# A change to a kernel

A Trainium2 kernel in raw Bass. Each change is traced through the code before it is run; then its result is given, and at the end why.

## The inputs

From the reference program:

~~~python
kernel_name = 'mk_prb_d1_jaxref_r4_0bb327'
_drawn_inputs = setup_inputs
def setup_inputs(seed: int=0):
    np.random.seed(seed)
    _w = jnp.asarray
    def _L0_attn_setup():
        import jax, jax.numpy as jnp
        import numpy as np
        H = 16
        SEG = 512
        DIL = 8
        BLOCK_M = 64
        key = jax.random.key(seed)
        k1, k2, k3 = jax.random.split(key, 3)
        B, M, D = (2, 2048, 256)
        x = jax.random.normal(k1, (B, M, D), dtype=jnp.float32)
        Wqkv = jax.random.normal(k2, (3 * D, D), dtype=jnp.float32) * 0.02
        Wout = jax.random.normal(k3, (D, D), dtype=jnp.float32) * 0.02
        return {'x': x, 'Wqkv': Wqkv, 'Wout': Wout}
    _L0_attn_in = _L0_attn_setup()
    def _L0_ffn_setup():
        import jax, jax.numpy as jnp
        import numpy as np
        HIDDEN = 256
        INTER = 1024
        key = jax.random.key(seed)
        k1, k2, k3, k4, k5 = jax.random.split(key, 5)
        hidden_states = jax.random.normal(k1, (4, 512, HIDDEN), dtype=jnp.float32)
        W1 = jax.random.normal(k2, (HIDDEN, INTER), dtype=jnp.float32) * (1.0 / np.sqrt(HIDDEN))
        b1 = jax.random.normal(k3, (INTER,), dtype=jnp.float32) * 0.02
        W2 = jax.random.normal(k4, (INTER, HIDDEN), dtype=jnp.float32) * (1.0 / np.sqrt(INTER))
        b2 = jax.random.normal(k5, (HIDDEN,), dtype=jnp.float32) * 0.02
        return {'hidden_states': hidden_states, 'W1': W1, 'b1': b1, 'W2': W2, 'b2': b2}
    _L0_ffn_in = _L0_ffn_setup()
    _d = {'L0_attn_x': _L0_attn_in['x'], 'L0_attn_Wqkv': _L0_attn_in['Wqkv'], 'L0_attn_Wout': _L0_attn_in['Wout'], 'L0_ffn_W1': _L0_ffn_in['W1'], 'L0_ffn_b1': _L0_ffn_in['b1'], 'L0_ffn_W2': _L0_ffn_in['W2'], 'L0_ffn_b2': _L0_ffn_in['b2']}
    _x0 = _d['L0_attn_x']
    _d['L0_attn_x'] = jax.random.normal(jax.random.fold_in(jax.random.key(seed), 1), (16, 1024, 256), dtype=_x0.dtype)
    del _x0
    return _d
def setup_inputs(seed=0):
    import zlib
    import numpy as np
    out = dict(_drawn_inputs(seed))
    spreads = {}
    factors = {'L0_attn_Wqkv': 5.357, 'L0_attn_Wout': 5.332, 'L0_ffn_b1': 4.93, 'L0_ffn_b2': 3.541}
    for name, (base, spread) in spreads.items():
        noise = np.random.default_rng([zlib.crc32(name.encode()), seed]).standard_normal(out[name].shape)
        drawn = base * np.exp(spread * noise) if base else spread * noise
        out[name] = jnp.asarray(drawn.astype(out[name].dtype))
    for name, factor in factors.items():
        out[name] = (out[name] * factor).astype(out[name].dtype)
    return out
~~~

## The kernel

This version passes the check below. Parts that the changes do not touch are left out, as marked.

~~~python
from contextlib import ExitStack
import concourse.bass as bass
from concourse import mybir
F32 = mybir.dt.float32
F32R = mybir.dt.float32r
ALU = mybir.AluOpType
ACT = mybir.ActivationFunctionType
AX = mybir.AxisListType
P = 128
H = 16
HD = 16
SEG = 512
DIL = 8
BLOCK_M = 64
KEYS = SEG // DIL
T = SEG // P
NB = SEG // BLOCK_M
PB = P // NB
PAIRS = H // 2
PW = 2 * HD
PR = 3 * PW
QUADS = 2
D = H * HD
DH = D // P
EPS = 1e-5
GUARD = 1e-10
def ln_attention_ffn(nc, x, wq_t, wkv_t, wout_t, w1, b1, w2, b2, out):
    NSEG = x.shape[0] * x.shape[1] // SEG
    INTER = w1.shape[1]
    NH = INTER // P
    SCALE = float(HD) ** -0.5
    HBUF = 4
    LAG = 2
    EARLY = 6
    YB = 2
    PAIR_ORDER = [half * (PAIRS // 2) + j for j in range(PAIRS // 2) for half in range(DH)]
    Q_PACKED = 16 * 3
    K_PACKED = 16 * 3
    assert D == 256 and x.shape[2] == D and NSEG % 2 == 0 and NH == PAIRS and 2 * KEYS == P
    assert T == 4 and PB * NB == P
    x_rows = x.rearrange("b (s p t) d -> (b s) p t d", p=P, t=T)
    x_key_rows = x.rearrange("b (k i) d -> (b k) i d", i=DIL)[:, 0]
    out_rows = out.rearrange("b (s p t) d -> (b s) p t d", p=P, t=T)
    with ExitStack() as ctx:
        def sb(name, shape, dt):
            return ctx.enter_context(nc.sbuf_tensor(name, shape, dt))
        def sem(name):
            return ctx.enter_context(nc.semaphore(name))
# ... lines 49 to 59 left out
        w2s = [sb(f"w2_{n}", [P, NH, D], F32R) for n in ("hi", "lo")]
# ... lines 61 to 71 left out
        q_part = [sb(f"q_{n}", [P, DH, SEG], F32R) for n in ("hi", "lo")]
# ... lines 73 to 76 left out
        k_part = [sb(f"k_{n}", [P, DH, P], F32R) for n in ("hi", "lo")]
        k_pack = sb("k_pack", [P, PAIRS // 2, DH, P], F32R)
        k_dram = nc.dram_tensor("k_dram", [2, PAIRS // 2, PW, DH * P], F32).ap()
        s_max = sb("s_max", [P, PAIRS, NB], F32)
        w_exp = sb("w_exp", [P, PAIRS, SEG], F32)
# ... lines 82 to 85 left out
        den_dram = nc.dram_tensor("den_dram", [P // PW, 2, QUADS, SEG], F32).ap()
        rden_dram = nc.dram_tensor("rden_dram", [P // PW, 2, QUADS, SEG], F32).ap()
# ... lines 88 to 93 left out
        w2_raw = w_exp[:].rearrange("p a b -> p (a b)")[:, DH * INTER:].rearrange("p (c n) -> p c n", c=NH)
# ... lines 95 to 97 left out
        def bank(name):
            return ctx.enter_context(nc.psum_tensor(name, [P, SEG], F32))
        misc_banks = ctx.enter_context(nc.psum_tensor("misc", [P, 2, SEG], F32))
        misc = [misc_banks[:, i] for i in range(2)]
        h_bank = [bank(f"h_bank{i}") for i in range(2)]
        s_banks = ctx.enter_context(nc.psum_tensor("s_banks", [P, 2, SEG], F32))
        s_bank = [s_banks[:, i] for i in range(2)]
        pv_banks = [misc_banks, s_banks]
        y_bank = [bank(f"y_bank{i}") for i in range(YB)]
        def key_banks(s):
            return (s_bank[0], s_bank[1]) if isinstance(s, int) and s == -2 else (misc[1], misc[0])
# ... lines 109 to 124 left out
        w1_lo = [sem(f"w1_lo{i}") for i in range(2)]
        w2_hi = [sem(f"w2_hi{i}") for i in range(2)]
        w2_lo = [sem(f"w2_lo{i}") for i in range(2)]
# ... lines 128 to 137 left out
        xn_ready = sem("xn_ready")
# ... lines 139 to 151 left out
        q_lo = sem("q_lo")
        pair_packed = [sem(f"pair_packed{j}") for j in range(PAIRS // 2)]
        k_out = sem("k_out")
        k_packed = sem("k_packed")
        v_ready = sem("v_ready")
        k_hi = sem("k_hi")
        k_lo = sem("k_lo")
        s_psum = sem("s_psum")
        max_ready = sem("max_ready")
        s_shifted = sem("s_shifted")
# ... lines 162 to 173 left out
        att_lo = sem("att_lo")
        h_psum = sem("h_psum")
        h_ready = sem("h_ready")
        h_hi = sem("h_hi")
        h_lo = sem("h_lo")
        h_used = sem("h_used")
        y_psum = sem("y_psum")
        y_ready = sem("y_ready")
        y_stored = [sem(f"y_stored{i}") for i in range(2)]
        def query_banks(s):
            return y_bank if isinstance(s, int) and s == -2 else h_bank
        def past(count):
            return max(count, 0) if isinstance(count, int) else count
        def iterations(eng, first_step, lead_step, step):
            def fixed(s):
                step(s, s % 2, s >= 0, 0 <= s + 1 < NSEG, s + 2 < NSEG, s + 3 < NSEG)
            first_step()
            lead_step()
            for s in range(2):
                fixed(s)
            with eng.Fori(1, NSEG // 2 - 2) as half:
                step(half * 2, 0, True, True, True, True)
                step(half * 2 + 1, 1, True, True, True, True)
            for s in range(NSEG - 4, NSEG):
                fixed(s)
        def tiles(par):
            return T + 1 - par
        def tile_steps(s, ffn):
            if isinstance(s, int) and s == -1:
                return {i: i for i in range(LAG, EARLY)}, {i: i - LAG for i in range(LAG, EARLY)}
            if isinstance(s, int) and s == 0:
                return {LAG + 2 + i: EARLY + LAG + i for i in range(NH - EARLY - LAG)}, \
                       {LAG + 2 + i: EARLY - LAG + i for i in range(NH - EARLY)}
            if not ffn:
                return {}, {}
            return {i: i for i in range(LAG, NH)}, {i: i - LAG for i in range(LAG, NH)}
        def tail_tiles(s, attention):
            if isinstance(s, int) and s < 0:
                return 0, [(0, 1), (EARLY, EARLY + 1)][s + 2]
            return s + 1, (0, 1) if attention else ()
        def w1_half(tile, half):
            return tile[:, :, half * (INTER // 2):(half + 1) * (INTER // 2)]
        def w2_half(tile, half):
            return tile[:, half * (NH // 2):(half + 1) * (NH // 2)]
        def f32(tile):
            return tile.bitcast(F32)
        block = ctx.enter_context(nc.Block())
        @block.sync
        def _(sp):
            def load_x(seg, par):
                sp.dma_start(x_raw[:, par], x_rows[seg]).then_inc(x_loaded[par], 16)
            def load_keys(seg):
                sp.dma_start(x_keys[:], x_key_rows[bass.ds(seg * KEYS, P)]).then_inc(x_keys_loaded, 16)
            def first_step():
# ... lines 228 to 231 left out
                sp.dma_start(w1_raw, w1.rearrange("(c p) n -> p c n", p=P)).then_inc(w1_loaded, 16)
                sp.dma_start(w2_raw, w2.rearrange("(c p) n -> p c n", p=P)).then_inc(w2_loaded, 16)
                load_x(1, 1)
                sp.dma_start(b1_cols[:], b1).then_inc(const_loaded, 16)
                sp.dma_start(b2_rows[:], b2.partition_broadcast(P)).then_inc(const_loaded, 16)
                wout_heads = wout_t.rearrange("(c j a d) n -> c a j d n", c=DH, a=2, d=HD)
                for c in range(DH):
                    for a in range(2):
                        sp.dma_start(wout_raw[a::2, c], wout_heads[c, a]).then_inc(wout_loaded, 16)
                keys_to_dram(-2)
                pack(-2, 0)
                pack_keys(-2)
                for j in range(1, PAIRS // 2):
                    pack(-2, j)
            def keys_to_dram(s):
                sp.wait_ge(k_hi, s + 3)
                sp.dma_start(k_dram[0].rearrange("j d n -> (j d) n"),
                             f32(k_part[0][:]).rearrange("p c n -> p (c n)")).then_inc(k_out, 16)
                sp.wait_ge(k_lo, s + 3)
                sp.dma_start(k_dram[1].rearrange("j d n -> (j d) n"),
                             f32(k_part[1][:]).rearrange("p c n -> p (c n)")).then_inc(k_out, 16)
            def pack_keys(s):
                sp.wait_ge(k_out, (s + 3) * 32)
                for r, part in enumerate((0, 0, 1)):
                    sp.dma_start(f32(k_pack[PW * r:PW * (r + 1)]).rearrange("d j c n -> d j (c n)"),
                                 k_dram[part].rearrange("j d n -> d j n")).then_inc(k_packed, 16)
            def pack(s, j):
                if j == 0:
                    sp.wait_ge(q_hi, (s + 3) * DH)
                    sp.wait_ge(q_lo, (s + 3) * DH)
                for r, part in enumerate((0, 1, 0)):
                    sp.dma_start(f32(q_pack[PW * r:PW * (r + 1), j::PAIRS // 2, :]),
                                 f32(q_part[part][PW * j:PW * (j + 1)])).then_inc(pair_packed[j], 16)
            def den_to_dram(s):
                sp.wait_ge(num_den_ready, (s + 1) * QUADS)
                for a in range(2):
                    sp.dma_start(den_dram[:, a], num_den[1 - a::PW, :, a]).then_inc(den_out, 16)
            def den_spread(s):
                sp.wait_ge(den_out, (s + 1) * 32)
                sp.dma_start(den[:], den_dram.rearrange("j a q (c n) -> (j a q c) n", c=P // H)).then_inc(den_in, 16)
                sp.dma_start(num_den[1::2, :, 0], num_den[1::2, :, 1]).then_inc(num_merged, 16)
            def rden_to_dram(s):
                sp.wait_ge(rden_ready, s + 1)
                sp.dma_start(rden_dram.rearrange("j a q (c n) -> (j a q c) n", c=P // H), rden[:]).then_inc(rden_out, 16)
            def rden_spread(s):
                sp.wait_ge(rden_out, (s + 1) * 16)
                for j in range(P // PW):
                    sp.dma_start(rden_rows[PW * j:PW * (j + 1)].rearrange("p q n -> p (q n)"),
                                 rden_dram[j].rearrange("a q n -> a (q n)").unsqueeze(0).to_broadcast([HD, 2, QUADS * SEG])
                                 ).then_inc(rden_rows_in, 16)
            def lead_step():
                sp.wait_ge(k_packed, K_PACKED)
                keys_to_dram(-1)
                sp.wait_ge(x_b2_ready, 1)
                sp.wait_ge(xn_ready, 1)
                load_x(2, 0)
                sp.wait_ge(xn_keys_ready, 2)
                load_keys(2)
                sp.wait_ge(s_psum, PAIRS)
                pack_keys(-1)
                pack(-1, 0)
                den_to_dram(0)
                pack(-1, 1)
                den_spread(0)
                pack(-1, 2)
                pack(-1, 3)
            def step(s, par, ffn, attention, norm, load):
                if ffn:
                    rden_to_dram(s)
                if isinstance(s, int) and s == 0:
                    rden_spread(s)
                if load:
                    sp.wait_ge(x_b2_ready, s + 2)
                    sp.wait_ge(xn_ready, s + 2)
                    load_x(s + 3, 1 - par)
                if load and par == 1:
                    sp.wait_ge(xn_keys_ready, s + 3)
                    load_keys(s + 3)
                if ffn and not (isinstance(s, int) and s == 0):
                    rden_spread(s)
                if norm:
# ... lines 313 to 335 left out
        def _(pool):
# ... lines 337 to 342 left out
            def inverse_deviation(s, par):
                pool.wait_ge(stats_ready, s + 1)
                pool.wait_ge(xn_ready, past(s))
                pool.wait_ge(consts_made, 3)
                w = tiles(par)
                pool.tensor_tensor(var_eps[:, 0:w], mean_var[:, 0:w, 1], eps[:, 0:w], ALU.add).then_inc(var_ready, 1)
                pool.wait_ge(var_ready, s + 1)
                pool.tensor_tensor(rstd[:, 0:w], var_eps[:, 0:w], minus_half[:, 0:w],
                                   ALU.pow).then_inc(rstd_ready, 1)
            def hidden_lo(s, i):
                n = s * NH + i
                pool.wait_ge(h_ready, n + 1)
                pool.wait_ge(h_hi, n + 1)
                pool.wait_ge(h_used, past(n - HBUF + 1))
                pool.tensor_tensor(h_part[1][:, i % HBUF], h_full[:, i % HBUF], f32(h_part[0][:, i % HBUF]),
                                   ALU.subtract).then_inc(h_lo, 1)
            def attention_out(s, quad):
                pool.wait_ge(rden_rows_in, (s + 1) * 64)
                pool.wait_ge(num_merged, (s + 1) * 16)
                pool.wait_ge(att_hi, past((s - 1) * QUADS + quad + 1))
                pool.tensor_tensor(att[:, quad], num_den[:, quad, 0], rden_rows[:, quad], ALU.mult).then_inc(att_ready, 1)
            def attention_lo(s, quad, par):
                pool.wait_ge(att_ready, s * QUADS + quad + 1)
                pool.wait_ge(att_hi, s * QUADS + quad + 1)
                pool.tensor_tensor(att_part[1][:, par, quad], att[:, quad], f32(att_part[0][:, par, quad]),
                                   ALU.subtract).then_inc(att_lo, 1)
            def residual(s, par):
                if isinstance(s, int) and s == -1:
                    pool.wait_ge(const_loaded, 32)
                pool.wait_ge(x_loaded[1 - par], (s + par) * 8 + 16)
                pool.wait_ge(y_ready, past(s * YB))
                pool.tensor_tensor(x_b2[:, 1 - par], x_raw[:, 1 - par],
                                   b2_rows[:].unsqueeze(1).to_broadcast([P, T, D]), ALU.add).then_inc(x_b2_ready, 1)
            def step(s, par, ffn, attention, norm, load):
                first, _ = tile_steps(s, ffn)
                for i in range(LAG, NH):
                    if i in first:
                        hidden_lo(past(s), first[i])
                    if i == 2 and attention:
                        residual(s, par)
# ... lines 383 to 388 left out
                for i in tail:
                    hidden_lo(segment, i)
                if load:
                    inverse_deviation(s + 3, 1 - par)
            def first_step():
                inverse_deviation(0, 0)
                for half in range(2):
                    pool.wait_ge(w1_hi[half], 1)
                    pool.tensor_tensor(w1_half(w1s[1], half), w1_half(w1_raw, half), f32(w1_half(w1s[0], half)),
                                       ALU.subtract).then_inc(w1_lo[half], 1)
                pool.wait_ge(w2_hi[0], 1)
                pool.tensor_tensor(w2_half(w2s[1], 0), w2_half(w2_raw, 0), f32(w2_half(w2s[0], 0)),
                                   ALU.subtract).then_inc(w2_lo[0], 1)
                inverse_deviation(1, 1)
                for i in range(LAG):
                    hidden_lo(0, i)
            def lead_step():
                hidden_lo(0, 2)
                hidden_lo(0, 3)
                residual(-1, 1)
                hidden_lo(0, 4)
                hidden_lo(0, 5)
                inverse_deviation(2, 0)
                hidden_lo(0, EARLY)
                hidden_lo(0, EARLY + 1)
            iterations(pool, first_step, lead_step, step)
        @block.scalar
        def _(act):
            def weight_hi(raw, hi, loaded, count, done):
                act.wait_ge(loaded, count)
                act.copy(hi, raw).then_inc(done, 1)
            def hidden(s, i):
                n = s * NH + i
                if isinstance(n, int) and n == 0:
                    act.wait_ge(const_loaded, 32)
                act.wait_ge(h_psum, n + 1)
                act.wait_ge(h_lo, past(n - HBUF + 1))
                act.wait_ge(h_used, past(n - HBUF + 1))
                act.activation(h_part[0][:, i % HBUF], h_bank[i % 2][:], ACT.Relu,
                               bias=b1_cols[:, i:i + 1]).then_inc(h_hi, 1)
                act.activation(h_full[:, i % HBUF], h_bank[i % 2][:], ACT.Relu,
                               bias=b1_cols[:, i:i + 1]).then_inc(h_ready, 1)
            def exponential(s, n):
                pair = PAIR_ORDER[n]
                act.wait_ge(s_shifted, (s + 1) * PAIRS + n + 1)
                act.activation(w_exp[:, pair], w_exp[:, pair], ACT.Exp).then_inc(w_ready, 1)
            def attention_hi(s, quad, par):
                act.wait_ge(att_ready, s * QUADS + quad + 1)
                act.wait_ge(y_psum, past((s - 1) * YB))
                act.copy(att_part[0][:, par, quad], att[:, quad]).then_inc(att_hi, 1)
            def attention_drain(s, quad):
                n = (s + 1) * QUADS + quad + 1
                act.wait_ge(pv_psum, n)
                act.wait_ge(att_ready, past(n - QUADS))
                act.copy(num_den[:, quad], pv_banks[quad][:]).then_inc(num_den_ready, 1)
            def keys_hi(s):
                act.wait_ge(xkey_psum, s + 4)
                act.wait_ge(kv_psum, past(s + 2))
                act.copy(xkey[0][:].rearrange("p c k -> p (c k)"),
                         key_banks(s)[0][:, 0:DH * P]).then_inc(xkey_hi, 2)
            def transposed_hi(s, par):
                act.wait_ge(h_psum, past((s + 1) * NH))
                for c in range(DH):
                    act.wait_ge(xt_psum, (s + 2) * DH + c + 1)
                    act.copy(xt[0][:, par, c], misc[c][:]).then_inc(xt_hi, 1)
            def queries_hi(s, m):
                act.wait_ge(q_psum, (s + 2) * DH + m + 1)
                act.copy(q_part[0][:, m], query_banks(s)[m][:]).then_inc(q_hi, 1)
            def pair_keys_hi(s, par):
                act.wait_ge(k_ready, s + 3)
                act.copy(k_part[0][:], k_full[:, par]).then_inc(k_hi, 1)
            def first_step():
                weight_hi(wkv_raw, wkv[0][:], wkv_loaded, 16, wkv_hi)
                weight_hi(wq_raw, wq[0][:], wq_loaded, 16, wq_hi)
                keys_hi(-2)
                weight_hi(w1_half(w1_raw, 0), w1_half(w1s[0], 0), w1_loaded, 16, w1_hi[0])
                transposed_hi(-2, 0)
                weight_hi(w1_half(w1_raw, 1), w1_half(w1s[0], 1), w1_loaded, 16, w1_hi[1])
                weight_hi(w2_half(w2_raw, 0), w2_half(w2s[0], 0), w2_loaded, 16, w2_hi[0])
                queries_hi(-2, 0)
                pair_keys_hi(-2, 0)
                queries_hi(-2, 1)
                weight_hi(w2_half(w2_raw, 1), w2_half(w2s[0], 1), w2_loaded, 16, w2_hi[1])
                for i in range(LAG):
                    hidden(0, i)
                act.wait_ge(k_out, 32)
                pair_keys_hi(-1, 1)
            def lead_step():
                hidden(0, 2)
                hidden(0, 3)
                exponential(-1, 0)
                exponential(-1, 1)
                transposed_hi(-1, 1)
                exponential(-1, 2)
                hidden(0, 4)
                exponential(-1, 3)
                hidden(0, 5)
                exponential(-1, 4)
                exponential(-1, 5)
                act.wait_ge(pair_packed[3], Q_PACKED)
                queries_hi(-1, 0)
                exponential(-1, 6)
                queries_hi(-1, 1)
                exponential(-1, 7)
                attention_drain(-1, 0)
                attention_drain(-1, 1)
                hidden(0, EARLY)
                hidden(0, EARLY + 1)
                weight_hi(wout_raw, wout[0][:], wout_loaded, 64, wout_hi)
            def step(s, par, ffn, attention, norm, load):
                first, _ = tile_steps(s, ffn)
                for i in range(LAG, NH - 1):
                    if i == 3 and norm and par == 0:
                        keys_hi(s)
                    if attention:
                        exponential(s, i - LAG)
                    if i in first:
                        hidden(past(s), first[i])
                if ffn and not attention:
                    for quad in range(QUADS):
# ... lines 509 to 511 left out
                if NH - 1 in first:
                    hidden(s, NH - 1)
                if attention:
                    exponential(s, PAIRS - 3)
# ... lines 516 to 536 left out
        def _(dve):
            def weight_lo(raw, hi, lo, hi_made, done):
                dve.wait_ge(hi_made, 1)
                dve.tensor_tensor(lo[:], raw, f32(hi[:]), ALU.subtract).then_inc(done, 1)
# ... lines 541 to 547 left out
            dve.wait_ge(k_mask_psum, 1)
            dve.tensor_copy(k_mask[:], s_bank[1][:, 0:P]).then_inc(masks_made, 1)
            def statistics(s, par):
                dve.wait_ge(x_loaded[par], (s - par) * 8 + 16)
                for t in range(T):
                    op = dve.bn_stats(stats[:, t], x_raw[:, par, t])
                if par == 0:
                    dve.wait_ge(x_keys_loaded, s * 8 + 16)
                    op = dve.bn_stats(stats[:, T], x_keys[:])
                op.then_inc(stats_part, 1)
            def mean_variance(s, par):
                for t in range(tiles(par)):
                    op = dve.bn_aggr(mean_var[:, t], stats[:, t])
                op.then_inc(stats_ready, 1)
            def statistics_done(s):
                dve.wait_ge(stats_part, s + 1)
                dve.wait_ge(var_ready, past(s))
            def normalise_keys(s):
                dve.wait_ge(stats_ready, s + 1)
                dve.wait_ge(rstd_ready, s + 1)
                dve.wait_ge(xkey_psum, past(s))
                dve.tensor_scalar(xn_keys[:], x_keys[:], mean_var[:, T, 0:1], rstd[:, T:T + 1],
                                  ALU.subtract, ALU.mult).then_inc(xn_keys_ready, 2)
            def keys_lo(s):
                dve.wait_ge(xkey_hi, s + 4)
                dve.tensor_tensor(xkey[1][:].rearrange("p c k -> p (c k)"), key_banks(s)[0][:, 0:DH * P],
                                  f32(xkey[0][:]).rearrange("p c k -> p (c k)"),
                                  ALU.subtract).then_inc(xkey_lo, 2)
            def drain_kv(s):
                dve.wait_ge(kv_psum, s + 4)
                dve.tensor_copy(kv[:], key_banks(s)[1][:]).then_inc(kv_ready, 2)
            def mask_k(s):
                dve.wait_ge(kt_psum, s + 4)
                kt = key_banks(s)[0][:, 0:DH * P].rearrange("p (c s k) -> p c s k", c=DH, s=2)
                for seg in range(2):
                    dve.tensor_tensor(k_full[:, seg].rearrange("p c (a k) -> p c a k", a=2),
                                      kt[:, :, seg].unsqueeze(2).to_broadcast([P, DH, 2, KEYS]),
                                      k_mask[:].rearrange("p (a k) -> p a k", a=2).unsqueeze(1).to_broadcast(
                                          [P, DH, 2, KEYS]), ALU.mult).then_inc(k_ready, 1)
            def normalise(s, par):
                dve.wait_ge(stats_ready, s + 1)
                dve.wait_ge(rstd_ready, s + 1)
                dve.wait_ge(xt_psum, past(s * DH))
                for t in range(T):
                    op = dve.tensor_scalar(xn[:, t], x_raw[:, par, t], mean_var[:, t, 0:1], rstd[:, t:t + 1],
                                           ALU.subtract, ALU.mult)
                    if isinstance(s, int) and s == 0 and t < T - 1:
                        op.then_inc(xn_part, 1)
                op.then_inc(xn_ready, 1)
            def shift_scores(s, n):
                pair = PAIR_ORDER[n]
                ps = s_bank[n % 2].rearrange("p (t n i) -> p t n i", t=T, n=NB)
                dve.wait_ge(s_psum, (s + 1) * PAIRS + n + 1)
                dve.tensor_reduce(s_max[:, pair], ps.rearrange("p t n i -> p n t i"), AX.XY,
                                  ALU.max).then_inc(max_ready, 1)
                if n == 0:
                    dve.wait_ge(pv_psum, past((s + 1) * QUADS))
                dve.wait_ge(max_ready, (s + 1) * PAIRS + n + 1)
                top = s_max[:, pair].unsqueeze(1).unsqueeze(3).to_broadcast([P, T, NB, PB])
                dve.tensor_tensor(w_exp[:, pair].rearrange("p (t n i) -> p t n i", t=T, n=NB), ps, top,
                                  ALU.subtract).then_inc(s_shifted, 1)
            def invert_den(s):
                dve.wait_ge(den_in, (s + 1) * 16)
                dve.tensor_scalar(den[:], den[:], GUARD, None, ALU.add).then_inc(den_guarded, 1)
                dve.wait_ge(den_guarded, s + 1)
                dve.wait_ge(rden_out, past(s * 16))
                dve.reciprocal(rden[:], den[:]).then_inc(rden_ready, 1)
# ... lines 615 to 627 left out
            def transposed_lo(s, par):
                for c in range(DH):
                    dve.wait_ge(xt_hi, (s + 2) * DH + c + 1)
                    dve.tensor_tensor(xt[1][:, par, c], misc[c][:], f32(xt[0][:, par, c]),
                                      ALU.subtract).then_inc(xt_lo, 1)
            def keys_projected_lo(s, par):
                dve.wait_ge(k_hi, s + 3)
                dve.tensor_tensor(k_part[1][:], k_full[:, par], f32(k_part[0][:]), ALU.subtract).then_inc(k_lo, 1)
            def queries_lo(s, m):
                dve.wait_ge(q_hi, (s + 2) * DH + m + 1)
                dve.tensor_tensor(q_part[1][:, m], query_banks(s)[m][:], f32(q_part[0][:, m]),
                                  ALU.subtract).then_inc(q_lo, 1)
            def pair_values(s, par):
                dve.wait_ge(kv_ready, s + 3)
                dve.wait_ge(pv_psum, past((s + 1) * QUADS))
                for a in range(2):
                    dve.tensor_copy(
                        v[a * KEYS:(a + 1) * KEYS, par].rearrange("p n (d a) -> p n d a", a=2)[:, :, :, a],
                        kv[par * KEYS:(par + 1) * KEYS, D:].rearrange("p (n a d) -> p n a d", a=2, d=HD)[:, :, a, :]
                    ).then_inc(v_ready, 1)
# ... lines 648 to 687 left out
            def first_step():
                statistics(0, 0)
                statistics_done(0)
                mean_variance(0, 0)
                weight_lo(wkv_raw, wkv[0], wkv[1], wkv_hi, wkv_lo)
                normalise_keys(0)
                normalise(0, 0)
                keys_lo(-2)
                weight_lo(wq_raw, wq[0], wq[1], wq_hi, wq_lo)
                transposed_lo(-2, 0)
                drain_kv(-2)
                mask_k(-2)
                queries_lo(-2, 0)
                keys_projected_lo(-2, 0)
                queries_lo(-2, 1)
                statistics(1, 1)
                statistics_done(1)
                mean_variance(1, 1)
                pair_values(-2, 0)
                weight_lo(w2_half(w2_raw, 1), w2_half(w2s[0], 1), w2_half(w2s[1], 1), w2_hi[1], w2_lo[1])
                dve.wait_ge(k_out, 32)
                keys_projected_lo(-1, 1)
                normalise(1, 1)
            def lead_step():
                for n in range(PAIRS):
                    if n == 1:
                        dve.wait_ge(w2_lo[0], 1)
                    if n == 4:
                        transposed_lo(-1, 1)
                    shift_scores(-1, n)
                    if n == 6:
                        queries_lo(-1, 0)
                queries_lo(-1, 1)
                statistics(2, 0)
                statistics_done(2)
                mean_variance(2, 0)
                pair_values(-1, 1)
                weight_lo(wout_raw, wout[0], wout[1], wout_hi, wout_lo)
            iterations(dve, first_step, lead_step, step)
        @block.tensor
        def _(pe):
            def three_products(ps, pairs, start, stop, alone=True):
                for c, (stationary, moving) in enumerate(pairs):
                    for n, (a, b) in enumerate(((0, 0), (0, 1), (1, 0))):
                        mm = pe.matmul(ps, stationary[a], moving[b], start=start and c == 0 and n == 0,
                                       stop=stop and c == len(pairs) - 1 and n == 2, skip_group_check=not alone)
                return mm
            def first_product(s, i, par, attention=True):
                n = s * NH + i
                if isinstance(s, int) and s == 0 and i % (NH // 2) == 0:
                    pe.wait_ge(w1_lo[i // (NH // 2)], 1)
                if isinstance(n, int) and n in (EARLY, EARLY + 1):
                    pe.wait_ge(q_lo, 2 * DH)
                elif i < 2 and attention:
                    pe.wait_ge(q_lo, (s + 1) * DH + i + 1)
                elif i >= 2:
                    pe.wait_ge(h_ready, n - 1)
                three_products(h_bank[i % 2][:],
                               [([w[:, c, i * P:(i + 1) * P] for w in w1s], [x_[:, par, c] for x_ in xt])
                                for c in range(DH)], True, True).then_inc(h_psum, 1)
            def second_product(s, i, tokens=range(T)):
                n = s * NH + i
                if isinstance(s, int) and s == 0 and i % (NH // 2) == 0:
                    pe.wait_ge(w2_lo[i // (NH // 2)], 1)
                if isinstance(s, int) and s == 0 and i == 0:
                    pe.wait_ge(q_lo, DH)
                if 0 in tokens:
                    pe.wait_ge(h_hi, n + 1)
                    pe.wait_ge(h_lo, n + 1)
                for t in tokens:
                    if i == 0 and t % 2 == 0:
                        pe.wait_ge(y_ready, past((s - 1) * YB + t // 2 + 1))
                    mm = three_products(y_bank[t // 2][:, (t % 2) * D:(t % 2 + 1) * D],
                                        [([h[:, i % HBUF, t * P:(t + 1) * P] for h in h_part],
                                          [w[:, i, :] for w in w2s])], i == 0 and t % 2 == 0, False, alone=False)
                if T - 1 in tokens:
                    mm.then_inc(h_used, 1)
            def output_product(s, par):
                pe.wait_ge(att_hi, (s + 1) * QUADS)
                pe.wait_ge(att_lo, (s + 1) * QUADS)
                if isinstance(s, int) and s == 0:
                    pe.wait_ge(wout_lo, 1)
                for t in range(T):
                    mm = three_products(y_bank[t // 2][:, (t % 2) * D:(t % 2 + 1) * D],
                                        [([a[:, par, m, t * P:(t + 1) * P] for a in att_part],
                                          [w[:, m, :] for w in wout]) for m in range(DH)],
                                        False, t % 2 == 1, alone=False)
                    if t % 2 == 1:
                        mm.then_inc(y_psum, 1)
            def scores(s, n):
                pair = PAIR_ORDER[n]
                if n % 2 == 0:
                    pe.wait_ge(pair_packed[n // 2], (s + 2) * Q_PACKED)
                if n == 0:
                    pe.wait_ge(num_den_ready, past((s + 1) * QUADS))
                    pe.wait_ge(k_packed, (s + 2) * K_PACKED)
                pe.wait_ge(s_shifted, past((s + 1) * PAIRS + n - 1))
                pe.matmul(s_bank[n % 2], k_pack[0:PR, pair % (PAIRS // 2), pair // (PAIRS // 2)], q_pack[0:PR, pair], start=True,
                          stop=True).then_inc(s_psum, 1)
            def transpose_x(s, par):
                if isinstance(s, int) and s == -2:
                    for t in range(T):
                        if t < T - 1:
                            pe.wait_ge(xn_part, t + 1)
                        else:
                            pe.wait_ge(xn_ready, 1)
                        for c in range(DH):
                            mm = pe.transpose(misc[c][:, t * P:(t + 1) * P], xn[:, t, c * P:(c + 1) * P], identity[:])
                            if t == T - 1:
                                mm.then_inc(xt_psum, 1)
                    return
                pe.wait_ge(xn_ready, s + 3)
                pe.wait_ge(num_den_ready, past((s + 1) * QUADS))
                if par == 0 and not (isinstance(s, int) and s == -2):
                    pe.wait_ge(kv_ready, s + 4)
                    pe.wait_ge(k_ready, s + 4)
                for c in range(DH):
                    for t in range(T):
                        mm = pe.transpose(misc[c][:, t * P:(t + 1) * P], xn[:, t, c * P:(c + 1) * P], identity[:])
                    mm.then_inc(xt_psum, 1)
            def transpose_keys(s):
                pe.wait_ge(xn_keys_ready, s + 4)
                pe.wait_ge(num_den_ready, past((s + 1) * QUADS))
                for c in range(DH):
                    mm = pe.transpose(key_banks(s)[0][:, c * P:(c + 1) * P], xn_keys[:, c * P:(c + 1) * P], identity[:])
                mm.then_inc(xkey_psum, 2)
            def keys_values(s):
                if isinstance(s, int) and s == -2:
                    pe.wait_ge(wkv_lo, 1)
                pe.wait_ge(xkey_hi, s + 4)
                pe.wait_ge(xkey_lo, s + 4)
                pe.wait_ge(num_den_ready, past((s + 1) * QUADS))
                three_products(key_banks(s)[1][:], [([k[:, c] for k in xkey], [w[:, c] for w in wkv]) for c in range(DH)],
                               True, True).then_inc(kv_psum, 2)
            def transpose_k(s):
                pe.wait_ge(kv_ready, s + 4)
                for m in range(DH):
                    mm = pe.transpose(key_banks(s)[0][:, m * P:(m + 1) * P], kv[:, m * P:(m + 1) * P], identity[:])
                mm.then_inc(kt_psum, 2)
            def queries(s, par, m):
                if isinstance(s, int) and s == -2:
                    pe.wait_ge(wq_lo, 1)
                pe.wait_ge(xt_hi, (s + 3) * DH)
                pe.wait_ge(xt_lo, (s + 3) * DH)
                if isinstance(s, int) and s == -1:
                    pe.wait_ge(h_ready, EARLY)
                elif not (isinstance(s, int) and s == -2):
                    pe.wait_ge(h_ready, past(s * NH + NH - 1 + m))
                three_products(query_banks(s)[m][:], [([w[:, c, m * P:(m + 1) * P] for w in wq],
                                               [x_[:, par, c] for x_ in xt]) for c in range(DH)],
                               True, True).then_inc(q_psum, 1)
            def weighted_values_waits(s, norm):
                pe.wait_ge(v_ready, (s + 2) * 2)
                pe.wait_ge(w_ready, (s + 2) * PAIRS)
                if norm:
                    pe.wait_ge(xt_lo, (s + 3) * DH)
            def weighted_values(s, quad, par):
                for j in range(PAIRS // QUADS):
                    pair = quad * (PAIRS // QUADS) + j
                    for a in range(2):
                        rows = slice(a * KEYS, (a + 1) * KEYS)
                        mm = pe.matmul(pv_banks[quad][PW * j:PW * (j + 1), a], v[rows, 1 - par, pair], w_exp[rows, pair],
                                       start=True, stop=True)
                mm.then_inc(pv_psum, 1)
            def step(s, par, ffn, attention, norm, load):
                first, second = tile_steps(s, ffn)
# ... lines 854 to 882 left out
                if ffn:
                    second_product(s, NH - 1, range(T - 1, T))
                if attention:
                    weighted_values(s, 0, par)
                    weighted_values(s, 1, par)
                segment, tail = tail_tiles(s, attention)
                for i in tail:
                    first_product(segment, i, 1 - par if attention else par, norm)
                if ffn:
                    output_product(s, par)
            pe.wait_ge(consts_made, 3)
            pe.wait_ge(masks_made, 2)
            pe.transpose(s_bank[1][:, 0:P], k_mask_t[:], identity[:]).then_inc(k_mask_psum, 1)
            def first_step():
                transpose_keys(-2)
                transpose_x(-2, 0)
                keys_values(-2)
                queries(-2, 0, 0)
                transpose_k(-2)
                queries(-2, 0, 1)
                for i in range(LAG):
                    first_product(0, i, 0, False)
            def lead_step():
                first_product(0, 2, 0)
                first_product(0, 3, 0)
                second_product(0, 0)
                scores(-1, 0)
                scores(-1, 1)
                second_product(0, 1)
                transpose_x(-1, 1)
                scores(-1, 2)
                first_product(0, 4, 0)
                scores(-1, 3)
                second_product(0, 2)
                scores(-1, 4)
                first_product(0, 5, 0)
                scores(-1, 5)
                second_product(0, 3)
                queries(-1, 1, 0)
                scores(-1, 6)
                queries(-1, 1, 1)
                scores(-1, 7)
                weighted_values_waits(-1, True)
                weighted_values(-1, 0, 1)
                weighted_values(-1, 1, 1)
                first_product(0, EARLY, 0)
                first_product(0, EARLY + 1, 0)
            iterations(pe, first_step, lead_step, step)
def kernel(L0_attn_x, L0_attn_Wqkv, L0_attn_Wout, L0_ffn_W1, L0_ffn_b1, L0_ffn_W2, L0_ffn_b2):
    import numpy as np
    import concourse.bacc as bacc
# ... lines 934 to 947 left out
    args = [nc.dram_tensor(name, a.shape, mybir.dt.from_np(a.dtype), kind="ExternalInput").ap()
            for name, a in arrays.items()]
    out = nc.dram_tensor("out", arrays["x"].shape, F32, kind="ExternalOutput").ap()
# ... lines 951 to 954 left out
~~~

## The check

Each version is built for the chip and then run in the instruction-level simulator with its race detector on. The run must end, and the outputs must be finite and agree with the reference within bounds. A version can fail by a data race, a semaphore race, a deadlock, NaN or inf, wrong values, a read of memory that it has not written, or a refusal by the build. The simulator fills memory that was never written with NaN and refuses most reads of bytes that still belong to an earlier tile. The race detector takes semaphore waits and drains, with what follows from them, as order. Queue order serves between TensorE's matmuls and transposes, except in the row-tile case below; on another engine it does not order a compute instruction's write after an earlier compute instruction's read, whatever the distance. It also counts as data races, when nothing orders them, two engines on one PSUM bank and 32-partition quadrant, reads included; two matmuls from different row tiles of one tiling mode into one bank and quadrant; and two Pool instructions in which different Q7 cores both read or both write the same 16 partitions, the cores being counted from each operand's start partition. A wait on an engine's compute instruction covers its earlier compute instructions. Most reads of SBUF or PSUM bytes last written under another tensor's name are refused, padding included.

## Change 1, to the kernel above

~~~diff
--- before.py
+++ after.py
@@ -31,7 +31,7 @@
     SCALE = float(HD) ** -0.5
     HBUF = 4
     LAG = 2
-    EARLY = 6
+    EARLY = 5
     YB = 2
     PAIR_ORDER = [half * (PAIRS // 2) + j for j in range(PAIRS // 2) for half in range(DH)]
     Q_PACKED = 16 * 3
@@ -180,6 +180,12 @@
         y_psum = sem("y_psum")
         y_ready = sem("y_ready")
         y_stored = [sem(f"y_stored{i}") for i in range(2)]
+        def pair_order(s):
+            return range(PAIRS) if isinstance(s, int) and s == -1 else PAIR_ORDER
+        def score_bank(s, n):
+            if isinstance(s, int) and s == -1 and n in (2, 3):
+                return misc[n % 2]
+            return s_bank[n % 2]
         def query_banks(s):
             return y_bank if isinstance(s, int) and s == -2 else h_bank
         def past(count):
@@ -238,11 +244,6 @@
                 for c in range(DH):
                     for a in range(2):
                         sp.dma_start(wout_raw[a::2, c], wout_heads[c, a]).then_inc(wout_loaded, 16)
-                keys_to_dram(-2)
-                pack(-2, 0)
-                pack_keys(-2)
-                for j in range(1, PAIRS // 2):
-                    pack(-2, j)
             def keys_to_dram(s):
                 sp.wait_ge(k_hi, s + 3)
                 sp.dma_start(k_dram[0].rearrange("j d n -> (j d) n"),
@@ -251,7 +252,7 @@
                 sp.dma_start(k_dram[1].rearrange("j d n -> (j d) n"),
                              f32(k_part[1][:]).rearrange("p c n -> p (c n)")).then_inc(k_out, 16)
             def pack_keys(s):
-                sp.wait_ge(k_out, (s + 3) * 32)
+                sp.wait_ge(k_out, (s + 2) * 32)
                 for r, part in enumerate((0, 0, 1)):
                     sp.dma_start(f32(k_pack[PW * r:PW * (r + 1)]).rearrange("d j c n -> d j (c n)"),
                                  k_dram[part].rearrange("j d n -> d j n")).then_inc(k_packed, 16)
@@ -280,14 +281,12 @@
                                  rden_dram[j].rearrange("a q n -> a (q n)").unsqueeze(0).to_broadcast([HD, 2, QUADS * SEG])
                                  ).then_inc(rden_rows_in, 16)
             def lead_step():
-                sp.wait_ge(k_packed, K_PACKED)
-                keys_to_dram(-1)
                 sp.wait_ge(x_b2_ready, 1)
                 sp.wait_ge(xn_ready, 1)
                 load_x(2, 0)
                 sp.wait_ge(xn_keys_ready, 2)
                 load_keys(2)
-                sp.wait_ge(s_psum, PAIRS)
+                keys_to_dram(-1)
                 pack_keys(-1)
                 pack(-1, 0)
                 den_to_dram(0)
@@ -397,17 +396,16 @@
                     pool.tensor_tensor(w1_half(w1s[1], half), w1_half(w1_raw, half), f32(w1_half(w1s[0], half)),
                                        ALU.subtract).then_inc(w1_lo[half], 1)
                 pool.wait_ge(w2_hi[0], 1)
+                pool.wait_ge(k_lo, 1)
                 pool.tensor_tensor(w2_half(w2s[1], 0), w2_half(w2_raw, 0), f32(w2_half(w2s[0], 0)),
                                    ALU.subtract).then_inc(w2_lo[0], 1)
                 inverse_deviation(1, 1)
-                for i in range(LAG):
+            def lead_step():
+                pool.wait_ge(xn_ready, 2)
+                for i in range(4):
                     hidden_lo(0, i)
-            def lead_step():
-                hidden_lo(0, 2)
-                hidden_lo(0, 3)
                 residual(-1, 1)
                 hidden_lo(0, 4)
-                hidden_lo(0, 5)
                 inverse_deviation(2, 0)
                 hidden_lo(0, EARLY)
                 hidden_lo(0, EARLY + 1)
@@ -429,7 +427,7 @@
                 act.activation(h_full[:, i % HBUF], h_bank[i % 2][:], ACT.Relu,
                                bias=b1_cols[:, i:i + 1]).then_inc(h_ready, 1)
             def exponential(s, n):
-                pair = PAIR_ORDER[n]
+                pair = pair_order(s)[n]
                 act.wait_ge(s_shifted, (s + 1) * PAIRS + n + 1)
                 act.activation(w_exp[:, pair], w_exp[:, pair], ACT.Exp).then_inc(w_ready, 1)
             def attention_hi(s, quad, par):
@@ -469,27 +467,25 @@
                 pair_keys_hi(-2, 0)
                 queries_hi(-2, 1)
                 weight_hi(w2_half(w2_raw, 1), w2_half(w2s[0], 1), w2_loaded, 16, w2_hi[1])
-                for i in range(LAG):
-                    hidden(0, i)
-                act.wait_ge(k_out, 32)
-                pair_keys_hi(-1, 1)
             def lead_step():
+                hidden(0, 0)
+                hidden(0, 1)
+                exponential(-1, 0)
                 hidden(0, 2)
+                exponential(-1, 1)
                 hidden(0, 3)
-                exponential(-1, 0)
-                exponential(-1, 1)
+                exponential(-1, 2)
+                exponential(-1, 3)
                 transposed_hi(-1, 1)
-                exponential(-1, 2)
-                hidden(0, 4)
-                exponential(-1, 3)
-                hidden(0, 5)
                 exponential(-1, 4)
                 exponential(-1, 5)
-                act.wait_ge(pair_packed[3], Q_PACKED)
-                queries_hi(-1, 0)
+                act.wait_ge(s_psum, PAIRS)
+                pair_keys_hi(-1, 1)
+                hidden(0, 4)
                 exponential(-1, 6)
-                queries_hi(-1, 1)
                 exponential(-1, 7)
+                for m in range(DH):
+                    queries_hi(-1, m)
                 attention_drain(-1, 0)
                 attention_drain(-1, 1)
                 hidden(0, EARLY)
@@ -595,8 +591,8 @@
                         op.then_inc(xn_part, 1)
                 op.then_inc(xn_ready, 1)
             def shift_scores(s, n):
-                pair = PAIR_ORDER[n]
-                ps = s_bank[n % 2].rearrange("p (t n i) -> p t n i", t=T, n=NB)
+                pair = pair_order(s)[n]
+                ps = score_bank(s, n).rearrange("p (t n i) -> p t n i", t=T, n=NB)
                 dve.wait_ge(s_psum, (s + 1) * PAIRS + n + 1)
                 dve.tensor_reduce(s_max[:, pair], ps.rearrange("p t n i -> p n t i"), AX.XY,
                                   ALU.max).then_inc(max_ready, 1)
@@ -696,28 +692,27 @@
                 weight_lo(wq_raw, wq[0], wq[1], wq_hi, wq_lo)
                 transposed_lo(-2, 0)
                 drain_kv(-2)
+                statistics(1, 1)
+                statistics_done(1)
                 mask_k(-2)
                 queries_lo(-2, 0)
                 keys_projected_lo(-2, 0)
+                mean_variance(1, 1)
                 queries_lo(-2, 1)
-                statistics(1, 1)
-                statistics_done(1)
-                mean_variance(1, 1)
-                pair_values(-2, 0)
-                weight_lo(w2_half(w2_raw, 1), w2_half(w2s[0], 1), w2_half(w2s[1], 1), w2_hi[1], w2_lo[1])
-                dve.wait_ge(k_out, 32)
-                keys_projected_lo(-1, 1)
-                normalise(1, 1)
             def lead_step():
                 for n in range(PAIRS):
-                    if n == 1:
+                    if n == 2:
+                        normalise(1, 1)
+                    if n == 4:
                         dve.wait_ge(w2_lo[0], 1)
-                    if n == 4:
+                    if n == 6:
+                        weight_lo(w2_half(w2_raw, 1), w2_half(w2s[0], 1), w2_half(w2s[1], 1), w2_hi[1], w2_lo[1])
                         transposed_lo(-1, 1)
+                        keys_projected_lo(-1, 1)
+                        pair_values(-2, 0)
                     shift_scores(-1, n)
-                    if n == 6:
-                        queries_lo(-1, 0)
-                queries_lo(-1, 1)
+                for m in range(DH):
+                    queries_lo(-1, m)
                 statistics(2, 0)
                 statistics_done(2)
                 mean_variance(2, 0)
@@ -777,13 +772,24 @@
             def scores(s, n):
                 pair = PAIR_ORDER[n]
                 if n % 2 == 0:
-                    pe.wait_ge(pair_packed[n // 2], (s + 2) * Q_PACKED)
+                    pe.wait_ge(pair_packed[n // 2], (s + 1) * Q_PACKED)
                 if n == 0:
                     pe.wait_ge(num_den_ready, past((s + 1) * QUADS))
-                    pe.wait_ge(k_packed, (s + 2) * K_PACKED)
+                    pe.wait_ge(k_packed, (s + 1) * K_PACKED)
                 pe.wait_ge(s_shifted, past((s + 1) * PAIRS + n - 1))
                 pe.matmul(s_bank[n % 2], k_pack[0:PR, pair % (PAIRS // 2), pair // (PAIRS // 2)], q_pack[0:PR, pair], start=True,
                           stop=True).then_inc(s_psum, 1)
+            def first_scores(group, queries_made, shifted):
+                pe.wait_ge(k_lo, 1)
+                pe.wait_ge(q_lo, queries_made)
+                pe.wait_ge(s_shifted, shifted)
+                for n, (a, b) in enumerate(((0, 0), (0, 1), (1, 0))):
+                    for pair in group:
+                        half, j = divmod(pair, PAIRS // DH)
+                        mm = pe.matmul(score_bank(-1, pair), k_part[a][PW * j:PW * (j + 1), half],
+                                       q_part[b][PW * j:PW * (j + 1), half], start=n == 0, stop=n == 2)
+                        if n == 2:
+                            mm.then_inc(s_psum, 1)
             def transpose_x(s, par):
                 if isinstance(s, int) and s == -2:
                     for t in range(T):
@@ -900,28 +906,22 @@
                 queries(-2, 0, 0)
                 transpose_k(-2)
                 queries(-2, 0, 1)
-                for i in range(LAG):
-                    first_product(0, i, 0, False)
             def lead_step():
+                first_scores(range(4), 1, 0)
+                first_product(0, 0, 0, False)
+                first_product(0, 1, 0, False)
                 first_product(0, 2, 0)
+                first_scores((4, 5), DH, 2)
                 first_product(0, 3, 0)
                 second_product(0, 0)
-                scores(-1, 0)
-                scores(-1, 1)
+                pe.wait_ge(s_shifted, 4)
+                transpose_x(-1, 1)
                 second_product(0, 1)
-                transpose_x(-1, 1)
-                scores(-1, 2)
+                first_scores((6, 7), DH, 6)
                 first_product(0, 4, 0)
-                scores(-1, 3)
                 second_product(0, 2)
-                scores(-1, 4)
-                first_product(0, 5, 0)
-                scores(-1, 5)
-                second_product(0, 3)
-                queries(-1, 1, 0)
-                scores(-1, 6)
-                queries(-1, 1, 1)
-                scores(-1, 7)
+                for m in range(DH):
+                    queries(-1, 1, m)
                 weighted_values_waits(-1, True)
                 weighted_values(-1, 0, 1)
                 weighted_values(-1, 1, 1)
~~~

### Trace

1. The diff in order:
   - `EARLY` 6 → 5, which alters `tile_steps`, `tail_tiles`, and the PE waits that name `EARLY`.
   - New `pair_order` and `score_bank`: for s = -1 the pairs go 0..7, and n = 2, 3 use `misc[0]`, `misc[1]`.
   - SP: the s = -2 packing through DRAM is removed; `pack_keys` waits for `(s + 2) * 32`; `lead_step` loses its `k_packed` and `s_psum` waits and moves `keys_to_dram(-1)` later.
   - Pool: a `k_lo` wait is added before the w2 low half; the `hidden_lo` calls move into `lead_step` behind `xn_ready` 2.
   - ACT: `hidden` 0, 1 and `pair_keys_hi(-1, 1)` move into `lead_step`, the latter behind `s_psum` 8; the `k_out` and `pair_packed[3]` waits go.
   - DVE: `shift_scores` uses the new order and banks; `normalise(1, 1)` moves to n == 2, the `w2_lo[0]` wait to n == 4, the w2 low half 1 to n == 6.
   - PE: `scores` waits one batch less; new `first_scores` reads `k_part` and `q_part` directly; `lead_step` is reordered.

2. Are the new matmul operands and arithmetic right? For pair 5, `divmod(5, 4)` gives half 1, j 1. The stationary is `k_part[a][32:64, 1]` [32, 128], the moving `q_part[b][32:64, 1]` [32, 512], and the output is one 2 KiB bank. This matches `q_pack[..., j::4, :]` and `k_pack[..., pair % 4, pair // 4]`. The products (0,0), (0,1), (1,0) equal the packed hi·hi, hi·lo, lo·hi. The interleaved groups occupy different banks, so no start flag clears another group's bits.

3. Do different row tiles meet in a bank? Pairs 0..3 use row tiles 0..3 in `s_bank[0]`, `s_bank[1]`, `misc[0]`, `misc[1]`, one bank each. Pairs 4, 5 use row tiles 0, 1 in the `s_bank`s, after `s_shifted` 2. Pairs 6, 7 use row tiles 2, 3 in those banks, after `s_shifted` 6, so pairs 4, 5 were computed and read. The Trainium skill says that different row tiles cannot write one PSUM bank at the same time; `pe.wait_ge(s_shifted, shifted)` keeps them apart.

4. Are the banks free before pairs 0..3? `misc` was read by `transposed_hi/lo(-2)`; `queries(-2)` waited for `xt_hi` and `xt_lo` 2. `s_bank[1]` was drained before `transpose_k` passed `kv_ready`. `s_bank[0]` is read by both halves of `mask_k`, which precede `keys_projected_lo(-2, 0)` on DVE, and `k_lo` 1 covers them. `q_lo` 1 means half 0 of q is written. `transpose_x(-1, 1)` rewrites `misc` only after `s_shifted` 4. These places close.

5. Are `k_part` and `q_part` overwritten too soon? `act.wait_ge(s_psum, PAIRS)` stands before `pair_keys_hi(-1, 1)`, so all direct scores have read them. DVE's `keys_projected_lo(-1, 1)` waits for `k_hi` 2, which follows that. `queries_hi(-1, m)` stands later on ACT. This closes.

6. Who else owns the bytes that `shift_scores` writes? `w2_raw` is `w_exp` flattened from `DH * INTER` = 2048 elements on. `w_exp` has 8 * 512 = 4096 elements, so `w2_raw` is pairs 4..7; its half 0 is pairs 4, 5 and half 1 is pairs 6, 7. The wait at n == 4 and `weight_lo` at n == 6 protect these. The offset is exactly the size of `w1_raw` [128, 2, 1024]. The line that defines `w1_raw` is left out; the offset named `DH * INTER` points to the first 2048 elements of `w_exp`, pairs 0..3. On that layout, half 0 of w1 covers pairs 0 and 2, and half 1 covers pairs 1 and 3.

7. Question: what orders Pool's reads of `w1_raw` before DVE's writes to `w_exp[:, 0]` and `w_exp[:, 1]`? The reads are `pool.tensor_tensor(w1_half(w1s[1], half), w1_half(w1_raw, half), ...)`, incrementing `w1_lo[half]`. Before change 1, `normalise(1, 1)` stood in DVE's `first_step` and waited for `rstd_ready` 2. That increment comes from `inverse_deviation(1, 1)`, behind both w1 halves on Pool, so it covered them.

8. After the change, shifts 0 and 1 run before `normalise(1, 1)`. For n = 0, `s_psum` must reach 1, `pv_psum` 0 and `max_ready` 1. The PE waits behind `s_psum` 1 are `consts_made`, masks, `xn_keys_ready`, `xn_part`, `xn_ready`, `wkv_lo`, `wq_lo`, `xkey_hi/lo`, `kv_ready`, `xt_hi/lo`, `k_lo` and `q_lo`. None names `w1_lo`: the first such wait is in `first_product(0, 0, ...)`, which is issued after `first_scores(range(4), 1, 0)`.

9. Does another chain close it? ACT's increments behind `q_hi` and `k_hi` cover ACT's own w1 reads, but those ACT functions wait for loads, PE or DVE, not Pool's w1 work. DVE's `statistics_done(1)` waits for `var_ready` 1, Pool's instruction before the w1 subtractions. `rstd_ready` 1 also precedes them. Pool's new `k_lo` wait makes Pool follow DVE, the wrong direction, and stands after w1. So shifts 0 and 1 have no order against the Pool reads of the same bytes. From n = 2 on, `rstd_ready` 2 orders the rest.

10. Does the new lead deadlock? DVE shifts 0, 1 release PE's pairs 4, 5; `normalise(1, 1)` raises `xn_ready` to 2, releasing Pool's `hidden_lo`. PE's `second_product(0, 0)` needs `w2_lo[0]` and `h_lo` 1, both reachable. Pairs 6, 7 need `s_shifted` 6, before DVE's block on `k_hi` 2. They raise `s_psum` to 8, then ACT raises `k_hi`, and DVE goes on. `hidden(0, 4)` needs `h_used` 1, given by `second_product(0, 0)`. `queries(-1, 1, 0)` needs `h_ready` 5, given by hidden 4. No cycle here.

11. Does `EARLY` = 5 drop a tile? The lead makes first products 0..6 and second products 0..2. At s = 0 `tile_steps` gives first {4: 7}, second {4: 3, 5: 4, 6: 5}. The printed PE tail finishes tile 7; the placement of tile 6 and the middle of PE's `step` are left out.

12. Do the DRAM counts agree? One batch of keys fewer is sent: `pack_keys(-1)` waits for 32, and `scores(0, 0)` for 48 in `k_packed`, one batch. The steady waits inside the left-out `step` lines of SP, ACT and DVE cannot be checked for absolute counts.

13. Weighing: the score path is sound in value, row tiles and banks, and the lead does not lock. The moved `normalise(1, 1)` takes away the only printed order between Pool's w1 low-half reads and DVE's first two writes into `w_exp`. The overlap rests on the left-out `w1_raw` line, which the printed offset of `w2_raw` strongly suggests. A missing order counts as a race whatever the timing, and it comes before any effect of the steady counts. The forecast is a data race in `w_exp` at pairs 0 and 1.

Verdict before the run: it fails with a data race (chance of passing: 13 in 100).

### Result

The version failed with a data race.

~~~text
RaceCondition: Single-core race (core 0)
WRITE(w_exp) without proper synchronization with prior op READ(w_exp) which is Pool instruction #12, but this WRITE is only synchronized with Pool instructions through #11.
Prior Instruction I-438 :  PL TensorTensor wait:S[w1_hi0]>=1 out=[dt.float32r@w1_lo_set:[[2048, 128], [1024, 2], [1, 512]]] in=[dt.float32@w_exp_set:[[4096, 128], [1024, 2], [1, 512]], dt.float32@w1_hi_set:[[2048, 128], [1024, 2], [1, 512]]] op=AluOpType.subtract  update:S[w1_lo0]++1
Current Instruction I-1818 : DVE TensorTensor wait:S[max_ready]>=1 out=[dt.float32@w_exp_set:[[4096, 128], [1, 512]]] in=[dt.float32@s_banks_set:[[1024, 128], [1, 512]], dt.float32@s_max_set:[[64, 128], [0, 4], [1, 8], [0, 16]]] op=AluOpType.subtract  update:S[s_shifted]++1
~~~

## Trying a fix

Steps 8 and 9 found this: Pool #12, I-438, reads `w1_raw` in `w_exp` and raises `w1_lo0`; DVE's I-1818 knows Pool only through #11. The repair gives shift 0 `w1_lo[0]` and shift 1 `w1_lo[1]`; pairs 2 and 3 already follow `rstd_ready` 2.

~~~diff
--- before.py
+++ after.py
@@ -702,4 +702,6 @@
             def lead_step():
                 for n in range(PAIRS):
+                    if n < 2:
+                        dve.wait_ge(w1_lo[n], 1)
                     if n == 2:
                         normalise(1, 1)
~~~

Half 0 of w1 holds columns 0..511 and 1024..1535, half 1 the others, so each wait covers the pair written next. Pool's subtractions depend on no shift, so the waits close no cycle, and each also covers ACT's read through `w1_hi`. The remaining risk is a second fault: the left-out steady waits on `k_out`, `k_packed` or `pair_packed` may still count the removed batch, which would be likely to deadlock. Chance of passing: 77 in 100.

The patched version passed the check.

The patched version passed, so the two waits of `if n < 2:` close the reported race and the same slip at pair 1; it was not run on a chip. The patch cures the fault and keeps the reordered lead. Each wait also holds back `tensor_reduce`, which does not touch `w_exp`; the race needs only the subtraction after it to wait. The feared deadlock over left-out waits, a guess, did not appear.

## Why change 1 failed

The deciding rule comes from the check and the Trainium skill's architecture page: engines run independently unless a semaphore orders them, so a write needs an order after another engine's read of the same bytes.

Before the change DVE had `rstd_ready` 2 in `normalise(1, 1)`. A second order came through PE: `first_product(0, 0, ...)` waited for `w1_lo[0]`, and `second_product(0, 0)` for `w2_lo[0]` and `h_lo`, all before `scores(-1, 0)`. A chip could subtract from scores instead of w1 and spoil the low part of the weights.

The trace in hindsight. The forecast was right, and by the real cause. Steps 7 to 9 decided it.

Step 13 is false in "takes away the only printed order": the old PE `lead_step` also ran `second_product(0, 0)`, with waits on `w2_lo[0]` and `h_lo`, before `scores(-1, 0)`, and `first_product(0, 0, ...)` in the old `first_step` waited for `w1_lo[0]`. Change 1 put the first scores ahead of these waits too. For pair 1 there was a further order on DVE itself: the old `dve.wait_ge(w2_lo[0], 1)` at `n == 1`, which follows both w1 subtractions on Pool; the change moved it to `n == 4`.

Step 6 rested on the left-out `w1_raw` line; the message's access pattern for half 0 confirms the layout. Steps 11 and 12 left the steady part open; the patched version, which differs only by the two waits, settles that for the check.

To carry over. When work is moved ahead of other work in a start-up phase whose scratch buffer still holds raw weights, list every wait that stood before the first overwrite, on the writing engine and on the engines that feed it, and check that what is left still orders the overwrite after every engine's last read of those bytes.
